# A change to a kernel

A Trainium2 kernel in raw Bass. Each change is traced through the code before it is run; then its result is given, and at the end why.

## The inputs

From the reference program:

~~~python
kernel_name = 'mk_dlrm_tower_d1_rec_r8_3a2b06'
~~~

The reference program's inputs, by name, type and shape:

~~~text
r_dense_features: float32 [512, 128]
ids: int32 [512, 26]
tbl_0: float32 [1000, 128]
tbl_1: float32 [12500, 128]
tbl_2: float32 [1250, 128]
tbl_3: float32 [1000, 128]
tbl_4: float32 [12500, 128]
tbl_5: float32 [1250, 128]
tbl_6: float32 [1000, 128]
tbl_7: float32 [125000, 128]
tbl_8: float32 [12500, 128]
tbl_9: float32 [1250, 128]
tbl_10: float32 [1250, 128]
tbl_11: float32 [1250, 128]
tbl_12: float32 [1250, 128]
tbl_13: float32 [12500, 128]
tbl_14: float32 [1250, 128]
tbl_15: float32 [1250, 128]
tbl_16: float32 [12500, 128]
tbl_17: float32 [12500, 128]
tbl_18: float32 [1000, 128]
tbl_19: float32 [1250, 128]
tbl_20: float32 [12500, 128]
tbl_21: float32 [1000, 128]
tbl_22: float32 [1250, 128]
tbl_23: float32 [12500, 128]
tbl_24: float32 [1000, 128]
tbl_25: float32 [1250, 128]
W_top1: float32 [607, 512]
b_top1: float32 [512]
W_top2: float32 [512, 256]
b_top2: float32 [256]
W_top3: float32 [256, 1]
~~~

## The kernel

This version passes the check below.

~~~python
import numpy as np
import concourse.bass as bass
from concourse import mybir
from contextlib import ExitStack
FP32 = mybir.dt.float32
FP32R = mybir.dt.float32r
INT32 = mybir.dt.int32
UINT32 = mybir.dt.uint32
ACT = mybir.ActivationFunctionType
ALU = mybir.AluOpType
P = 128
B = 512
D = 128
TABLE_ROWS = [1000, 12500, 1250, 1000, 12500, 1250, 1000, 125000, 12500, 1250, 1250, 1250, 1250,
              12500, 1250, 1250, 12500, 12500, 1000, 1250, 12500, 1000, 1250, 12500, 1000, 1250]
TABLES = len(TABLE_ROWS)
N = TABLES + 1
NPAD = 32
H1, H2 = 512, 256
F1, F2 = H1 // P, H2 // P
PAIRS = N * (N - 1) // 2
TILES = B // P
QUADS = P // NPAD
LOOKUPS = 6
BY_SIZE = sorted(range(TABLES), key=lambda f: TABLE_ROWS[f])
LOOKED_UP = BY_SIZE[:LOOKUPS]
GATHERED = sorted(BY_SIZE[LOOKUPS:])
SLOT_FEATURES = [f + 1 for f in LOOKED_UP] + [0] + [f + 1 for f in GATHERED]
DENSE_SLOT = LOOKUPS
FILL = 4
HALF = (N - 1) // 2
VECS = HALF + 1
VEC_SLOTS = -(-VECS // QUADS)
FILLS = -(-(N - LOOKUPS) // FILL)
FILL_SLOTS = [range(max(LOOKUPS, N - FILL * (FILLS - k)), N - FILL * (FILLS - k - 1)) for k in range(FILLS)]
GROUP = P // NPAD
GROUPS = P // GROUP
BANK = 512
ROUND_BANKS = 2
GROUPS_PER_BANK = BANK // (GROUP * N)
ROUND = ROUND_BANKS * GROUPS_PER_BANK
ROUNDS = GROUPS // ROUND
CHUNKS = [-(-TABLE_ROWS[f] // P) for f in LOOKED_UP]
CHUNKS_MAX = max(CHUNKS)
CHUNK_BASE = [sum(CHUNKS[:u]) for u in range(LOOKUPS + 1)]
TABLE_BUFS = 3
ONEHOTS = 12
LOOKUP_PS = 2
ACT_QUADS = 1
ACT_CHUNKS = 2
def dve_chunks(u):
    n = CHUNKS[u] - ACT_CHUNKS
    return [range(0, n // 2), range(n // 2, n)]
def ring_runs(first, end):
    seam = -(-first // ONEHOTS) * ONEHOTS
    return [(first, seam), (seam, end)] if first < seam < end else [(first, end)]
def chunk_rows(u, c):
    full = CHUNKS[u] - 1
    return P if c < full else TABLE_ROWS[LOOKED_UP[u]] - full * P
def chunk_row_ids():
    p = np.arange(P)
    columns = [p * (CHUNKS[u] - 1) + c if c < CHUNKS[u] - 1 else p + P * c
               for u in range(LOOKUPS) for c in range(CHUNKS[u])]
    return np.stack(columns, axis=1).astype(np.float32)
def pair_row(a, b):
    a, b = min(a, b), max(a, b)
    return D + a * N - a * (a + 1) // 2 + (b - a - 1)
def interaction_rows():
    rows = np.full((P, VEC_SLOTS), D + PAIRS + D)
    for t in range(VECS):
        for m in range(N):
            n = t if t < HALF and t < m <= t + HALF else t + HALF
            if m != n and m != t and (t < HALF or m < HALF):
                rows[(t % QUADS) * NPAD + m, t // QUADS] = pair_row(SLOT_FEATURES[n], SLOT_FEATURES[m])
    return rows
def dlrm_tower(nc, dense, ids, lookup_ids, row_ids, tables, w1_pairs, w1_dense, w2, w3, b1, b2,
               ident, low_mask, out):
    ctx = ExitStack()
    with ctx:
        def sb(name, shape, dt=FP32):
            return ctx.enter_context(nc.sbuf_tensor(name, shape, dt))
        def pb(name, shape):
            return ctx.enter_context(nc.psum_tensor(name, shape, FP32))
        def sem(name):
            return ctx.enter_context(nc.semaphore(name))
        ids_sb = sb("ids_sb", [P, TILES, TABLES], INT32)
        dense_sb = sb("dense_sb", [P, TILES, D])
        rows_sb = sb("rows_sb", [P, TILES, len(GATHERED), D])
        table_sb = sb("table_sb", [P, TABLE_BUFS, CHUNKS_MAX, D])
        lookup_ids_sb = sb("lookup_ids_sb", [P, TABLE_BUFS, B], INT32)
        high_sb = sb("high_sb", [P, 2, CHUNKS_MAX, D], FP32R)
        low_sb = sb("low_sb", [P, 2, CHUNKS_MAX, D], FP32R)
        row_ids_sb = sb("row_ids_sb", [P, CHUNK_BASE[LOOKUPS]])
        onehot_sb = sb("onehot_sb", [P, ONEHOTS, B], FP32R)
        distance_sb = sb("distance_sb", [P, ACT_CHUNKS, B])
        ident_sb = sb("ident_sb", [P, P])
        mask_sb = sb("mask_sb", [P, HALF], INT32)
        w1p_sb = sb("w1p_sb", [P, VEC_SLOTS, H1])
        w1d_sb = sb("w1d_sb", [P, 2, H1])
        w2_sb = sb("w2_sb", [P, F1, H2])
        w3_sb = sb("w3_sb", [P, F2])
        b1_sb = sb("b1_sb", [P, F1])
        b2_sb = sb("b2_sb", [P, F2])
        feats = sb("feats", [P, B, NPAD])
        vecs = sb("vecs", [P, 2, VECS, GROUPS])
        pairs = sb("pairs", [P, VEC_SLOTS, B])
        h1_sb = sb("h1_sb", [P, F1, P])
        h2_sb = sb("h2_sb", [P, F2, P])
        y_sb = sb("y_sb", [1, B])
        turn_ps = [pb(f"turn_ps{i}", [P, FILL, P]) for i in range(2)]
        gram_ps = [pb(f"gram_ps{i}", [P, ROUND_BANKS, BANK]) for i in range(2)]
        ids_ps = gram_ps[1]
        h1_ps = pb("h1_ps", [P, F1, P])
        tail_ps = pb("tail_ps", [P, BANK])
        h2_ps = tail_ps[:, 0:H2].rearrange("p (f b) -> p f b", f=F2)
        y_ps = tail_ps[0:1, H2:H2 + P]
        ids_loaded = sem("ids_loaded")
        ident_loaded = sem("ident_loaded")
        dense_loaded = sem("dense_loaded")
        mask_loaded = sem("mask_loaded")
        row_ids_loaded = sem("row_ids_loaded")
        lookup_ids_loaded = [sem(f"lookup_ids_loaded{u}") for u in range(LOOKUPS)]
        table_loaded = [sem(f"table_loaded{u}") for u in range(LOOKUPS)]
        w1p_loaded = sem("w1p_loaded")
        w1d_loaded = sem("w1d_loaded")
        w2_loaded = sem("w2_loaded")
        small_loaded = sem("small_loaded")
        rows_gathered = [[sem(f"rows_gathered{t}_{k}") for k in range(FILLS)] for t in range(TILES)]
        ids_in_psum = sem("ids_in_psum")
        high_split = sem("high_split")
        low_split = sem("low_split")
        distance_made = sem("distance_made")
        onehot_dve = sem("onehot_dve")
        onehot_act = sem("onehot_act")
        chunk_used = sem("chunk_used")
        slots_zeroed = sem("slots_zeroed")
        w1d_summed = sem("w1d_summed")
        turned = sem("turned")
        copied_act = sem("copied_act")
        copied_dve = sem("copied_dve")
        gram_done = sem("gram_done")
        high_taken = sem("high_taken")
        low_taken = sem("low_taken")
        placed_act = sem("placed_act")
        placed_dve = sem("placed_dve")
        h1_done = sem("h1_done")
        h1_relu = sem("h1_relu")
        h2_done = sem("h2_done")
        h2_relu = sem("h2_relu")
        y_done = sem("y_done")
        y_copied = sem("y_copied")
        y_stored = sem("y_stored")
        plan = []
        for u in range(max(LOOKUPS, FILLS)):
            if u < LOOKUPS:
                plan.append(("lookup", u, 0, "act"))
            if u < FILLS:
                plan.append(("turn", 0, u, "act"))
        first_tile_fills = len(plan)
        for tile in range(1, TILES):
            for k in range(FILLS):
                plan.append(("turn", tile, k, "act" if k % 2 else "dve"))
        copied = {"act": copied_act, "dve": copied_dve}
        def plan_index(tile, k):
            return first_tile_fills + (tile - 1) * FILLS + k
        def copies(i, engine):
            return sum(p[3] == engine for p in plan[:i])
        def wait_copied(engine, i):
            for name, copied_by in copied.items():
                if copies(i, name):
                    engine.wait_ge(copied_by, copies(i, name))
        def wait_filled(engine, i):
            kind, u, _, _ = plan[i]
            if kind == "lookup":
                engine.wait_ge(chunk_used, CHUNK_BASE[u + 1])
            else:
                engine.wait_ge(turned, sum(p[0] == "turn" for p in plan[:i + 1]))
        block = ctx.enter_context(nc.Block())
        @block.sync
        def _(sp):
            def load_lookup(u):
                at, table, full = u % TABLE_BUFS, tables[LOOKED_UP[u]], CHUNKS[u] - 1
                if u >= TABLE_BUFS:
                    sp.wait_ge(onehot_act, ACT_CHUNKS * (u - TABLE_BUFS + 1))
                    sp.wait_ge(low_split, u - TABLE_BUFS + 1)
                sp.dma_start(lookup_ids_sb[:, at, :], lookup_ids[u:u + 1, :].to_broadcast([P, B])).then_inc(
                    lookup_ids_loaded[u], 16)
                sp.dma_start(table_sb[:, at, 0:full, :], table[0:full * P, :].rearrange(
                    "(p c) d -> p c d", c=full)).then_inc(table_loaded[u], 16)
                sp.dma_start(table_sb[0:chunk_rows(u, full), at, full, :],
                             table[full * P:, :]).then_inc(table_loaded[u], 16)
            sp.dma_start(ids_sb[:, :, :], ids).then_inc(ids_loaded, 16)
            sp.dma_start(row_ids_sb[:, :], row_ids).then_inc(row_ids_loaded, 16)
            load_lookup(0)
            sp.dma_start(ident_sb[:, :], ident).then_inc(ident_loaded, 16)
            sp.dma_start(dense_sb[:, :, :], dense).then_inc(dense_loaded, 16)
            for u in range(1, TABLE_BUFS):
                load_lookup(u)
            sp.dma_start(mask_sb[:, :], low_mask).then_inc(mask_loaded, 16)
            sp.dma_start(w1d_sb[:, :, :], w1_dense).then_inc(w1d_loaded, 16)
            sp.dma_start(b1_sb[:, :], b1).then_inc(small_loaded, 16)
            sp.dma_start(b2_sb[:, :], b2).then_inc(small_loaded, 16)
            sp.dma_start(w3_sb[:, :], w3).then_inc(small_loaded, 16)
            for u in range(TABLE_BUFS, LOOKUPS):
                load_lookup(u)
            sp.dma_start(w1p_sb[:, :, :], w1_pairs).then_inc(w1p_loaded, 16)
            sp.dma_start(w2_sb[:, :, :], w2).then_inc(w2_loaded, 16)
            sp.wait_ge(y_copied, TILES)
            sp.dma_start(out, y_sb[:, :]).then_inc(y_stored, 16)
            sp.wait_ge(y_stored, 16)
        @block.gpsimd
        def _(pool):
            pool.wait_ge(ids_loaded, 16)
            for tile in range(TILES):
                for k in range(FILLS):
                    for slot in FILL_SLOTS[k]:
                        if slot != DENSE_SLOT:
                            f = SLOT_FEATURES[slot] - 1
                            pool.indirect_dma_start(
                                out=rows_sb[:, tile, GATHERED.index(f), :], out_offset=None, in_=tables[f],
                                in_offset=bass.IndirectOffsetOnAxis(
                                    ids_sb[:, tile, f:f + 1].bitcast(UINT32), 0),
                            ).then_inc(rows_gathered[tile][k], 16)
        @block.tensor
        def _(pe):
            def fill(i):
                kind, tile, k, _ = plan[i]
                if i >= 2:
                    engine = plan[i - 2][3]
                    pe.wait_ge(copied[engine], copies(i - 1, engine))
                if kind == "lookup":
                    lookup(tile, turn_ps[i % 2][:, :, :].rearrange("p n b -> p (n b)"))
                else:
                    transposes(tile, k, turn_ps[i % 2])
            def transposes(tile, k, bank):
                if tile == 0 and k == 0:
                    pe.wait_ge(ident_loaded, 16)
                    pe.wait_ge(dense_loaded, 16)
                if gathers := sum(slot != DENSE_SLOT for slot in FILL_SLOTS[k]):
                    pe.wait_ge(rows_gathered[tile][k], 16 * gathers)
                for n, slot in enumerate(FILL_SLOTS[k]):
                    rows = dense_sb[:, tile, :] if slot == DENSE_SLOT else \
                        rows_sb[:, tile, slot - DENSE_SLOT - 1, :]
                    last = nc.tensor.transpose(bank[:, n, :], rows, ident_sb[:, :])
                last.then_inc(turned, 1)
            def lookup(u, bank):
                pe.wait_ge(high_split, u + 1)
                pe.wait_ge(low_split, u + 1)
                for c in range(CHUNKS[u]):
                    for part, chunks in enumerate(dve_chunks(u)):
                        if c == chunks[0]:
                            pe.wait_ge(onehot_dve, 2 * u + part + 1)
                    if c >= CHUNKS[u] - ACT_CHUNKS:
                        pe.wait_ge(onehot_act, ACT_CHUNKS * (u + 1) - (CHUNKS[u] - 1 - c))
                    rows = chunk_rows(u, c)
                    picked = onehot_sb[0:rows, (CHUNK_BASE[u] + c) % ONEHOTS, :]
                    nc.tensor.matmul(bank, high_sb[0:rows, u % 2, c, :], picked, start=c == 0, stop=False)
                    nc.tensor.matmul(bank, low_sb[0:rows, u % 2, c, :], picked,
                                     start=False, stop=c == CHUNKS[u] - 1).then_inc(chunk_used, 1)
            def gram_round(tile, r):
                i = tile * ROUNDS + r
                if i >= 2:
                    pe.wait_ge(low_taken, i - 1)
                for g in range(ROUND):
                    b = tile * P + (r * ROUND + g) * GROUP
                    c = g % GROUPS_PER_BANK * GROUP * N
                    last = nc.tensor.matmul(
                        gram_ps[i % 2][:, g // GROUPS_PER_BANK, c:c + GROUP * N],
                        feats[:, b:b + GROUP, :], feats[:, b:b + GROUP, 0:N], start=True, stop=True)
                last.then_inc(gram_done, 1)
            def layer1(tile):
                cols = slice(tile * P, (tile + 1) * P)
                if tile == 0:
                    pe.wait_ge(w1p_loaded, 16)
                    pe.wait_ge(w1d_summed, 1)
                else:
                    pe.wait_ge(h1_relu, F1 * tile)
                pe.wait_ge(placed_dve, (tile + 1) * ROUNDS)
                pe.wait_ge(placed_act, (tile + 1) * ROUNDS)
                for f in range(F1):
                    fs = slice(f * P, (f + 1) * P)
                    nc.tensor.matmul(h1_ps[:, f, :], w1d_sb[:, 0, fs], feats[:, cols, DENSE_SLOT],
                                     start=True, stop=False)
                    for s in range(VEC_SLOTS):
                        k = min(QUADS, VECS - s * QUADS) * NPAD
                        last = nc.tensor.matmul(h1_ps[:, f, :], w1p_sb[0:k, s, fs], pairs[0:k, s, cols],
                                                start=False, stop=s == VEC_SLOTS - 1)
                last.then_inc(h1_done, 1)
            def layer2(tile):
                if tile == 0:
                    pe.wait_ge(w2_loaded, 16)
                else:
                    pe.wait_ge(h2_relu, tile)
                    pe.wait_ge(y_copied, tile)
                for c in range(F2):
                    for f in range(F1):
                        if c == 0:
                            pe.wait_ge(h1_relu, F1 * tile + f + 1)
                        last = nc.tensor.matmul(h2_ps[:, c, :], w2_sb[:, f, c * P:(c + 1) * P], h1_sb[:, f, :],
                                                start=f == 0, stop=f == F1 - 1)
                last.then_inc(h2_done, 1)
            def layer3(tile):
                pe.wait_ge(h2_relu, tile + 1)
                if tile == 0:
                    pe.wait_ge(small_loaded, 48)
                for c in range(F2):
                    last = nc.tensor.matmul(y_ps, w3_sb[:, c:c + 1], h2_sb[:, c, :],
                                            start=c == 0, stop=c == F2 - 1)
                last.then_inc(y_done, 1)
            for i in range(first_tile_fills):
                fill(i)
            pe.wait_ge(slots_zeroed, 1)
            mlp = [layer1, layer2, layer3]
            for tile in range(TILES):
                wait_copied(pe, plan_index(tile + 1, 0))
                for r in range(max(ROUNDS, FILLS)):
                    if r < ROUNDS:
                        gram_round(tile, r)
                    if tile > 0 and r < len(mlp):
                        mlp[r](tile - 1)
                    if tile + 1 < TILES and r < FILLS:
                        fill(plan_index(tile + 1, r))
            for layer in mlp:
                layer(TILES - 1)
        def copy_fill(copy, i):
            kind, tile, k, _ = plan[i]
            if kind == "lookup":
                return copy(feats[:, :, tile], turn_ps[i % 2][:, :, :].rearrange("p n b -> p (n b)"))
            slots = FILL_SLOTS[k]
            return copy(feats[:, tile * P:(tile + 1) * P, slots.start:slots.stop].rearrange("p b n -> p n b"),
                        turn_ps[i % 2][:, 0:len(slots), :])
        def gram_columns(i, quad, first, count):
            at = gram_ps[i % 2][quad * NPAD:(quad + 1) * NPAD, :, 0:GROUPS_PER_BANK * GROUP * N]
            at = at.rearrange("p k (g c) -> p k g c", c=GROUP * N)
            return at[:, :, :, quad * N + first:quad * N + first + count]
        def vec_places(i, quad, last):
            tile, r = divmod(i, ROUNDS)
            at = vecs[quad * NPAD:(quad + 1) * NPAD, tile % 2, 0:last, r * ROUND:(r + 1) * ROUND]
            return at.rearrange("p t (k g) -> p k g t", k=ROUND_BANKS)
        def place(copy, placed, tile, r, quads):
            b = tile * P + r * ROUND * GROUP
            for to in quads:
                slots = len(range(to, VECS, QUADS))
                for q in range(QUADS):
                    last = copy(pairs[to * NPAD:(to + 1) * NPAD, 0:slots, b + q:b + ROUND * GROUP:GROUP],
                                vecs[q * NPAD:(q + 1) * NPAD, tile % 2, to:VECS:QUADS, r * ROUND:(r + 1) * ROUND])
            last.then_inc(placed, 1)
        @block.scalar
        def _(act):
            def fill(i):
                if plan[i][3] == "act":
                    wait_filled(act, i)
                    copy_fill(nc.scalar.copy, i).then_inc(copied_act, 1)
            def prepare(u):
                at, full, rest = u % TABLE_BUFS, CHUNKS[u] - 1, chunk_rows(u, CHUNKS[u] - 1)
                act.wait_ge(lookup_ids_loaded[u], 16)
                if u >= LOOKUP_PS:
                    act.wait_ge(onehot_dve, 2 * (u - LOOKUP_PS + 1))
                nc.scalar.copy(ids_ps[:, u % LOOKUP_PS, :], lookup_ids_sb[:, at, :]).then_inc(ids_in_psum, 1)
                act.wait_ge(table_loaded[u], 32)
                if u >= 2:
                    act.wait_ge(chunk_used, CHUNK_BASE[u - 1])
                nc.scalar.copy(high_sb[:, u % 2, 0:full, :], table_sb[:, at, 0:full, :])
                nc.scalar.copy(high_sb[0:rest, u % 2, full, :], table_sb[0:rest, at, full, :]).then_inc(high_split, 1)
                if u == 0:
                    act.wait_ge(row_ids_loaded, 16)
                for s in range(ACT_CHUNKS):
                    c = CHUNKS[u] - ACT_CHUNKS + s
                    row = CHUNK_BASE[u] + c
                    nc.scalar.activation(distance_sb[:, s, :], lookup_ids_sb[:, at, :], ACT.Abs,
                                         bias=row_ids_sb[:, row:row + 1], scale=-1.0).then_inc(distance_made, 1)
                    act.wait_ge(distance_made, u * ACT_CHUNKS + s + 1)
                    if row >= ONEHOTS:
                        act.wait_ge(chunk_used, row - ONEHOTS + 1)
                    nc.scalar.activation(onehot_sb[:, row % ONEHOTS, :], distance_sb[:, s, :], ACT.Relu,
                                         bias=1.0, scale=-1.0).then_inc(onehot_act, 1)
            def take_high(tile, r):
                i = tile * ROUNDS + r
                act.wait_ge(gram_done, i + 1)
                if r == 0 and tile >= 2:
                    act.wait_ge(placed_dve, (tile - 1) * ROUNDS)
                for q in range(QUADS):
                    last = nc.scalar.copy(vec_places(i, q, VECS), gram_columns(i, q, HALF, VECS))
                last.then_inc(high_taken, 1)
            def place_part(tile, r):
                act.wait_ge(low_taken, tile * ROUNDS + r + 1)
                place(nc.scalar.copy, placed_act, tile, r, range(QUADS - ACT_QUADS, QUADS))
            def copy_y(tile):
                act.wait_ge(y_done, tile + 1)
                nc.scalar.copy(y_sb[:, tile * P:(tile + 1) * P], y_ps).then_inc(y_copied, 1)
            prepare(0)
            prepare(1)
            for i in range(first_tile_fills):
                fill(i)
                if plan[i][0] == "lookup" and plan[i][1] + 2 < LOOKUPS:
                    prepare(plan[i][1] + 2)
            for tile in range(TILES):
                for r in range(max(ROUNDS, FILLS)):
                    if r < ROUNDS:
                        take_high(tile, r)
                    if 0 < r <= ROUNDS:
                        place_part(tile, r - 1)
                    if tile > 0 and r == 2:
                        copy_y(tile - 1)
                    if tile + 1 < TILES and r < FILLS:
                        fill(plan_index(tile + 1, r))
            copy_y(TILES - 1)
        @block.vector
        def _(dve):
            def fill(i):
                if plan[i][3] == "dve":
                    wait_filled(dve, i)
                    copy_fill(nc.vector.tensor_copy, i).then_inc(copied_dve, 1)
            def prepare(u):
                at, full, rest = u % TABLE_BUFS, CHUNKS[u] - 1, chunk_rows(u, CHUNKS[u] - 1)
                dve.wait_ge(ids_in_psum, u + 1)
                for part, chunks in enumerate(dve_chunks(u)):
                    first, end = CHUNK_BASE[u] + chunks[0], CHUNK_BASE[u] + chunks[-1] + 1
                    if end > ONEHOTS:
                        dve.wait_ge(chunk_used, end - ONEHOTS)
                    for a, b in ring_runs(first, end):
                        shape = [P, b - a, B]
                        last = nc.vector.tensor_tensor(
                            onehot_sb[:, a % ONEHOTS:a % ONEHOTS + b - a, :],
                            ids_ps[:, u % LOOKUP_PS, :].unsqueeze(1).to_broadcast(shape),
                            row_ids_sb[:, a:b].unsqueeze(2).to_broadcast(shape), ALU.is_equal)
                    last.then_inc(onehot_dve, 1)
                    if part == 0:
                        dve.wait_ge(high_split, u + 1)
                        nc.vector.tensor_tensor(low_sb[:, u % 2, 0:full, :], table_sb[:, at, 0:full, :],
                                                high_sb[:, u % 2, 0:full, :].bitcast(FP32), ALU.subtract)
                        nc.vector.tensor_tensor(low_sb[0:rest, u % 2, full, :], table_sb[0:rest, at, full, :],
                                                high_sb[0:rest, u % 2, full, :].bitcast(FP32),
                                                ALU.subtract).then_inc(low_split, 1)
            def take_low(tile, r):
                i = tile * ROUNDS + r
                dve.wait_ge(high_taken, i + 1)
                for q in range(QUADS):
                    where = mask_sb[q * NPAD:(q + 1) * NPAD, :].unsqueeze(1).unsqueeze(1)
                    where = where.to_broadcast([NPAD, ROUND_BANKS, GROUPS_PER_BANK, HALF])
                    last = nc.vector.copy_predicated(vec_places(i, q, HALF), where,
                                                     gram_columns(i, q, 0, HALF))
                last.then_inc(low_taken, 1)
            def place_part(tile, r):
                dve.wait_ge(low_taken, tile * ROUNDS + r + 1)
                place(nc.vector.tensor_copy, placed_dve, tile, r, range(QUADS - ACT_QUADS))
            def relu1(tile):
                dve.wait_ge(h1_done, tile + 1)
                if tile == 0:
                    dve.wait_ge(small_loaded, 48)
                else:
                    dve.wait_ge(h2_done, tile)
                for f in range(F1):
                    nc.vector.tensor_scalar(h1_sb[:, f, :], h1_ps[:, f, :], b1_sb[:, f:f + 1], 0.0,
                                            ALU.add, ALU.max).then_inc(h1_relu, 1)
            def relu2(tile):
                dve.wait_ge(h2_done, tile + 1)
                if tile > 0:
                    dve.wait_ge(y_done, tile)
                for c in range(F2):
                    last = nc.vector.tensor_scalar(h2_sb[:, c, :], h2_ps[:, c, :], b2_sb[:, c:c + 1], 0.0,
                                                   ALU.add, ALU.max)
                last.then_inc(h2_relu, 1)
            nc.vector.memset(feats[:, :, N:NPAD], 0.0).then_inc(slots_zeroed, 1)
            dve.wait_ge(row_ids_loaded, 16)
            for u in range(LOOKUPS):
                prepare(u)
            dve.wait_ge(w1d_loaded, 16)
            nc.vector.tensor_tensor(w1d_sb[:, 0, :], w1d_sb[:, 0, :], w1d_sb[:, 1, :], ALU.add).then_inc(w1d_summed, 1)
            dve.wait_ge(mask_loaded, 16)
            for tile in range(TILES):
                for r in range(max(ROUNDS, FILLS)):
                    if r < ROUNDS:
                        take_low(tile, r)
                        place_part(tile, r)
                    if tile > 0 and r == 0:
                        relu1(tile - 1)
                    if tile > 0 and r == 1:
                        relu2(tile - 1)
                    if tile + 1 < TILES and r < FILLS:
                        fill(plan_index(tile + 1, r))
            relu1(TILES - 1)
            relu2(TILES - 1)
def kernel(**inputs):
    import concourse.bacc as bacc
    from concourse.bass_utils import run_bass_kernel_spmd
    host = {name: np.asarray(a) for name, a in inputs.items()}
    w1 = host["W_top1"]
    w1_padded = np.concatenate([w1, np.zeros((1, H1), w1.dtype)])
    m = np.arange(P)[:, None] % NPAD
    t = np.arange(HALF)[None, :]
    split = lambda a, parts: np.ascontiguousarray(a.reshape(parts, P, -1).transpose(1, 0, 2))
    arrays = {
        "dense": split(host["r_dense_features"], TILES),
        "ids": split(host["ids"], TILES),
        "lookup_ids": np.ascontiguousarray(host["ids"][:, LOOKED_UP].T),
        "row_ids": chunk_row_ids(),
        "w1_pairs": w1_padded[interaction_rows()],
        "w1_dense": np.ascontiguousarray(np.stack([w1[:D], w1[D + PAIRS:]], axis=1)),
        "w2": split(host["W_top2"], F1),
        "w3": np.ascontiguousarray(host["W_top3"].reshape(F2, P).T),
        "b1": np.ascontiguousarray(host["b_top1"].reshape(F1, P).T),
        "b2": np.ascontiguousarray(host["b_top2"].reshape(F2, P).T),
        "ident": np.eye(P, dtype=np.float32),
        "low_mask": ((m > t) & (m <= t + HALF)).astype(np.int32),
    }
    for f in range(TABLES):
        arrays[f"tbl_{f}"] = np.ascontiguousarray(host[f"tbl_{f}"])
    nc = bacc.Bacc("TRN2", target_bir_lowering=False, num_devices=1)
    aps = {name: nc.dram_tensor(f"in_{name}", a.shape, mybir.dt.from_np(a.dtype), kind="ExternalInput").ap()
           for name, a in arrays.items()}
    out = nc.dram_tensor("y", (1, B), FP32, kind="ExternalOutput").ap()
    tables = [aps.pop(f"tbl_{f}") for f in range(TABLES)]
    dlrm_tower(nc, tables=tables, out=out, **aps)
    result = run_bass_kernel_spmd(nc, [{f"in_{name}": a for name, a in arrays.items()}], core_ids=[0])
    return result.results[0]["y"].reshape(B, 1)
~~~

## The check

Each version is built for the chip and then run in the instruction-level simulator with its race detector on. The run must end, and the outputs must be finite and agree with the reference within bounds. A version can fail by a data race, a semaphore race, a deadlock, NaN or inf, wrong values, a read of memory that it has not written, or a refusal by the build. The simulator fills memory that was never written with NaN and refuses most reads of bytes that still belong to an earlier tile.

## Change 1, to the kernel above

~~~diff
--- before.py
+++ after.py
@@ -21,7 +21,8 @@
 PAIRS = N * (N - 1) // 2
 TILES = B // P
 QUADS = P // NPAD
-LOOKUPS = 6
+LOOKUP_FROM = [0, 0, 0, 0, 1, 1, 1, 1]
+LOOKUPS = len(LOOKUP_FROM)
 BY_SIZE = sorted(range(TABLES), key=lambda f: TABLE_ROWS[f])
 LOOKED_UP = BY_SIZE[:LOOKUPS]
 GATHERED = sorted(BY_SIZE[LOOKUPS:])
@@ -31,8 +32,13 @@
 HALF = (N - 1) // 2
 VECS = HALF + 1
 VEC_SLOTS = -(-VECS // QUADS)
-FILLS = -(-(N - LOOKUPS) // FILL)
-FILL_SLOTS = [range(max(LOOKUPS, N - FILL * (FILLS - k)), N - FILL * (FILLS - k - 1)) for k in range(FILLS)]
+def gathered_slots(tile):
+    return range(sum(first <= tile for first in LOOKUP_FROM), N)
+def turn_fills(tile):
+    slots = gathered_slots(tile)
+    n = -(-len(slots) // FILL)
+    return [range(max(slots.start, N - FILL * (n - k)), N - FILL * (n - k - 1)) for k in range(n)]
+GATHERS = [(tile, slot) for tile in range(TILES) for slot in gathered_slots(tile) if slot != DENSE_SLOT]
 GROUP = P // NPAD
 GROUPS = P // GROUP
 BANK = 512
@@ -73,6 +79,41 @@
             if m != n and m != t and (t < HALF or m < HALF):
                 rows[(t % QUADS) * NPAD + m, t // QUADS] = pair_row(SLOT_FEATURES[n], SLOT_FEATURES[m])
     return rows
+def schedule():
+    steps = [("prepare", 0), ("prepare", 1)]
+    def lookup(u):
+        if u < LOOKUPS:
+            steps.append(("lookup", u))
+            if u + 2 < LOOKUPS:
+                steps.append(("prepare", u + 2))
+    first = LOOKUP_FROM.count(0)
+    for k in range(max(first, len(turn_fills(0)))):
+        if k < first:
+            lookup(k)
+        if k < len(turn_fills(0)):
+            steps.append(("turn", 0, k))
+    for tile in range(TILES - 1):
+        mlp = [["layer1", "relu1"], ["layer2", "relu2"], ["layer3", "copy_y"]] if tile > 0 else []
+        fills = len(turn_fills(tile + 1))
+        for r in range(max(ROUNDS, fills)):
+            if r < ROUNDS:
+                steps.append(("gram", tile, r))
+            if r < len(mlp):
+                steps += [(kind, tile - 1) for kind in mlp[r]]
+            if tile == 0:
+                lookup(first + r)
+            if r == ROUNDS - 1:
+                steps.append(("last_place", tile))
+            if r < fills - 1:
+                steps.append(("turn", tile + 1, r))
+        if tile == TILES - 2:
+            steps += [("layer1", tile), ("relu1", tile)]
+        steps.append(("turn", tile + 1, fills - 1))
+    steps += [("gram", TILES - 1, r) for r in range(ROUNDS)]
+    steps += [("layer2", TILES - 2), ("last_place", TILES - 1), ("relu2", TILES - 2)]
+    steps += [("layer1", TILES - 1), ("layer3", TILES - 2), ("copy_y", TILES - 2)]
+    steps += [(kind, TILES - 1) for kind in ("relu1", "layer2", "relu2", "layer3", "copy_y")]
+    return steps
 def dlrm_tower(nc, dense, ids, lookup_ids, row_ids, tables, w1_pairs, w1_dense, w2, w3, b1, b2,
                ident, low_mask, out):
     ctx = ExitStack()
@@ -85,7 +126,7 @@
             return ctx.enter_context(nc.semaphore(name))
         ids_sb = sb("ids_sb", [P, TILES, TABLES], INT32)
         dense_sb = sb("dense_sb", [P, TILES, D])
-        rows_sb = sb("rows_sb", [P, TILES, len(GATHERED), D])
+        rows_sb = sb("rows_sb", [P, len(GATHERS), D])
         table_sb = sb("table_sb", [P, TABLE_BUFS, CHUNKS_MAX, D])
         lookup_ids_sb = sb("lookup_ids_sb", [P, TABLE_BUFS, B], INT32)
         high_sb = sb("high_sb", [P, 2, CHUNKS_MAX, D], FP32R)
@@ -109,11 +150,11 @@
         y_sb = sb("y_sb", [1, B])
         turn_ps = [pb(f"turn_ps{i}", [P, FILL, P]) for i in range(2)]
         gram_ps = [pb(f"gram_ps{i}", [P, ROUND_BANKS, BANK]) for i in range(2)]
-        ids_ps = gram_ps[1]
         h1_ps = pb("h1_ps", [P, F1, P])
         tail_ps = pb("tail_ps", [P, BANK])
         h2_ps = tail_ps[:, 0:H2].rearrange("p (f b) -> p f b", f=F2)
         y_ps = tail_ps[0:1, H2:H2 + P]
+        ids_ps = [h1_ps[:, :, :].rearrange("p f b -> p (f b)"), tail_ps]
         ids_loaded = sem("ids_loaded")
         ident_loaded = sem("ident_loaded")
         dense_loaded = sem("dense_loaded")
@@ -125,7 +166,8 @@
         w1d_loaded = sem("w1d_loaded")
         w2_loaded = sem("w2_loaded")
         small_loaded = sem("small_loaded")
-        rows_gathered = [[sem(f"rows_gathered{t}_{k}") for k in range(FILLS)] for t in range(TILES)]
+        rows_gathered = [[sem(f"rows_gathered{t}_{k}") for k in range(len(turn_fills(t)))]
+                         for t in range(TILES)]
         ids_in_psum = sem("ids_in_psum")
         high_split = sem("high_split")
         low_split = sem("low_split")
@@ -150,31 +192,28 @@
         y_done = sem("y_done")
         y_copied = sem("y_copied")
         y_stored = sem("y_stored")
-        plan = []
-        for u in range(max(LOOKUPS, FILLS)):
-            if u < LOOKUPS:
-                plan.append(("lookup", u, 0, "act"))
-            if u < FILLS:
-                plan.append(("turn", 0, u, "act"))
-        first_tile_fills = len(plan)
-        for tile in range(1, TILES):
-            for k in range(FILLS):
-                plan.append(("turn", tile, k, "act" if k % 2 else "dve"))
+        steps = schedule()
+        fills = [step for step in steps if step[0] in ("lookup", "turn")]
+        def copier(step):
+            if step[0] == "lookup" or step[1] == 0:
+                return "act"
+            return "act" if step[2] % 2 else "dve"
         copied = {"act": copied_act, "dve": copied_dve}
-        def plan_index(tile, k):
-            return first_tile_fills + (tile - 1) * FILLS + k
         def copies(i, engine):
-            return sum(p[3] == engine for p in plan[:i])
+            return sum(copier(step) == engine for step in fills[:i])
         def wait_copied(engine, i):
             for name, copied_by in copied.items():
                 if copies(i, name):
                     engine.wait_ge(copied_by, copies(i, name))
+        def run(own):
+            for kind, *args in steps:
+                if kind in own:
+                    own[kind](*args)
         def wait_filled(engine, i):
-            kind, u, _, _ = plan[i]
-            if kind == "lookup":
-                engine.wait_ge(chunk_used, CHUNK_BASE[u + 1])
+            if fills[i][0] == "lookup":
+                engine.wait_ge(chunk_used, CHUNK_BASE[fills[i][1] + 1])
             else:
-                engine.wait_ge(turned, sum(p[0] == "turn" for p in plan[:i + 1]))
+                engine.wait_ge(turned, sum(kind == "turn" for kind, *_ in fills[:i + 1]))
         block = ctx.enter_context(nc.Block())
         @block.sync
         def _(sp):
@@ -212,38 +251,37 @@
         def _(pool):
             pool.wait_ge(ids_loaded, 16)
             for tile in range(TILES):
-                for k in range(FILLS):
-                    for slot in FILL_SLOTS[k]:
+                for k, slots in enumerate(turn_fills(tile)):
+                    for slot in slots:
                         if slot != DENSE_SLOT:
                             f = SLOT_FEATURES[slot] - 1
                             pool.indirect_dma_start(
-                                out=rows_sb[:, tile, GATHERED.index(f), :], out_offset=None, in_=tables[f],
+                                out=rows_sb[:, GATHERS.index((tile, slot)), :], out_offset=None, in_=tables[f],
                                 in_offset=bass.IndirectOffsetOnAxis(
                                     ids_sb[:, tile, f:f + 1].bitcast(UINT32), 0),
                             ).then_inc(rows_gathered[tile][k], 16)
         @block.tensor
         def _(pe):
-            def fill(i):
-                kind, tile, k, _ = plan[i]
+            def next_bank(step):
+                i = fills.index(step)
                 if i >= 2:
-                    engine = plan[i - 2][3]
+                    engine = copier(fills[i - 2])
                     pe.wait_ge(copied[engine], copies(i - 1, engine))
-                if kind == "lookup":
-                    lookup(tile, turn_ps[i % 2][:, :, :].rearrange("p n b -> p (n b)"))
-                else:
-                    transposes(tile, k, turn_ps[i % 2])
-            def transposes(tile, k, bank):
+                return turn_ps[i % 2]
+            def turn(tile, k):
+                bank, slots = next_bank(("turn", tile, k)), turn_fills(tile)[k]
                 if tile == 0 and k == 0:
                     pe.wait_ge(ident_loaded, 16)
                     pe.wait_ge(dense_loaded, 16)
-                if gathers := sum(slot != DENSE_SLOT for slot in FILL_SLOTS[k]):
+                if gathers := sum(slot != DENSE_SLOT for slot in slots):
                     pe.wait_ge(rows_gathered[tile][k], 16 * gathers)
-                for n, slot in enumerate(FILL_SLOTS[k]):
-                    rows = dense_sb[:, tile, :] if slot == DENSE_SLOT else \
-                        rows_sb[:, tile, slot - DENSE_SLOT - 1, :]
+                for n, slot in enumerate(slots):
+                    rows = dense_sb[:, tile, :] if slot == DENSE_SLOT else rows_sb[:, GATHERS.index((tile, slot)), :]
                     last = nc.tensor.transpose(bank[:, n, :], rows, ident_sb[:, :])
                 last.then_inc(turned, 1)
-            def lookup(u, bank):
+            def lookup(u):
+                cols = slice(LOOKUP_FROM[u] * P, B)
+                bank = next_bank(("lookup", u))[:, :, :].rearrange("p n b -> p (n b)")[:, cols]
                 pe.wait_ge(high_split, u + 1)
                 pe.wait_ge(low_split, u + 1)
                 for c in range(CHUNKS[u]):
@@ -253,12 +291,16 @@
                     if c >= CHUNKS[u] - ACT_CHUNKS:
                         pe.wait_ge(onehot_act, ACT_CHUNKS * (u + 1) - (CHUNKS[u] - 1 - c))
                     rows = chunk_rows(u, c)
-                    picked = onehot_sb[0:rows, (CHUNK_BASE[u] + c) % ONEHOTS, :]
+                    picked = onehot_sb[0:rows, (CHUNK_BASE[u] + c) % ONEHOTS, cols]
                     nc.tensor.matmul(bank, high_sb[0:rows, u % 2, c, :], picked, start=c == 0, stop=False)
                     nc.tensor.matmul(bank, low_sb[0:rows, u % 2, c, :], picked,
                                      start=False, stop=c == CHUNKS[u] - 1).then_inc(chunk_used, 1)
             def gram_round(tile, r):
                 i = tile * ROUNDS + r
+                if i == 0:
+                    pe.wait_ge(slots_zeroed, 1)
+                if r == 0:
+                    wait_copied(pe, 1 + fills.index(("turn", tile, len(turn_fills(tile)) - 1)))
                 if i >= 2:
                     pe.wait_ge(low_taken, i - 1)
                 for g in range(ROUND):
@@ -307,27 +349,15 @@
                     last = nc.tensor.matmul(y_ps, w3_sb[:, c:c + 1], h2_sb[:, c, :],
                                             start=c == 0, stop=c == F2 - 1)
                 last.then_inc(y_done, 1)
-            for i in range(first_tile_fills):
-                fill(i)
-            pe.wait_ge(slots_zeroed, 1)
-            mlp = [layer1, layer2, layer3]
-            for tile in range(TILES):
-                wait_copied(pe, plan_index(tile + 1, 0))
-                for r in range(max(ROUNDS, FILLS)):
-                    if r < ROUNDS:
-                        gram_round(tile, r)
-                    if tile > 0 and r < len(mlp):
-                        mlp[r](tile - 1)
-                    if tile + 1 < TILES and r < FILLS:
-                        fill(plan_index(tile + 1, r))
-            for layer in mlp:
-                layer(TILES - 1)
+            run({"lookup": lookup, "turn": turn, "gram": gram_round,
+                 "layer1": layer1, "layer2": layer2, "layer3": layer3})
         def copy_fill(copy, i):
-            kind, tile, k, _ = plan[i]
+            kind, which, *k = fills[i]
             if kind == "lookup":
-                return copy(feats[:, :, tile], turn_ps[i % 2][:, :, :].rearrange("p n b -> p (n b)"))
-            slots = FILL_SLOTS[k]
-            return copy(feats[:, tile * P:(tile + 1) * P, slots.start:slots.stop].rearrange("p b n -> p n b"),
+                cols = slice(LOOKUP_FROM[which] * P, B)
+                return copy(feats[:, cols, which], turn_ps[i % 2][:, :, :].rearrange("p n b -> p (n b)")[:, cols])
+            slots = turn_fills(which)[k[0]]
+            return copy(feats[:, which * P:(which + 1) * P, slots.start:slots.stop].rearrange("p b n -> p n b"),
                         turn_ps[i % 2][:, 0:len(slots), :])
         def gram_columns(i, quad, first, count):
             at = gram_ps[i % 2][quad * NPAD:(quad + 1) * NPAD, :, 0:GROUPS_PER_BANK * GROUP * N]
@@ -347,16 +377,18 @@
             last.then_inc(placed, 1)
         @block.scalar
         def _(act):
-            def fill(i):
-                if plan[i][3] == "act":
+            def copy_out(*step):
+                if copier(step) == "act":
+                    i = fills.index(step)
                     wait_filled(act, i)
                     copy_fill(nc.scalar.copy, i).then_inc(copied_act, 1)
             def prepare(u):
                 at, full, rest = u % TABLE_BUFS, CHUNKS[u] - 1, chunk_rows(u, CHUNKS[u] - 1)
+                cols = slice(LOOKUP_FROM[u] * P, B)
                 act.wait_ge(lookup_ids_loaded[u], 16)
                 if u >= LOOKUP_PS:
                     act.wait_ge(onehot_dve, 2 * (u - LOOKUP_PS + 1))
-                nc.scalar.copy(ids_ps[:, u % LOOKUP_PS, :], lookup_ids_sb[:, at, :]).then_inc(ids_in_psum, 1)
+                nc.scalar.copy(ids_ps[u % LOOKUP_PS][:, cols], lookup_ids_sb[:, at, cols]).then_inc(ids_in_psum, 1)
                 act.wait_ge(table_loaded[u], 32)
                 if u >= 2:
                     act.wait_ge(chunk_used, CHUNK_BASE[u - 1])
@@ -367,12 +399,12 @@
                 for s in range(ACT_CHUNKS):
                     c = CHUNKS[u] - ACT_CHUNKS + s
                     row = CHUNK_BASE[u] + c
-                    nc.scalar.activation(distance_sb[:, s, :], lookup_ids_sb[:, at, :], ACT.Abs,
+                    nc.scalar.activation(distance_sb[:, s, cols], lookup_ids_sb[:, at, cols], ACT.Abs,
                                          bias=row_ids_sb[:, row:row + 1], scale=-1.0).then_inc(distance_made, 1)
                     act.wait_ge(distance_made, u * ACT_CHUNKS + s + 1)
                     if row >= ONEHOTS:
                         act.wait_ge(chunk_used, row - ONEHOTS + 1)
-                    nc.scalar.activation(onehot_sb[:, row % ONEHOTS, :], distance_sb[:, s, :], ACT.Relu,
+                    nc.scalar.activation(onehot_sb[:, row % ONEHOTS, cols], distance_sb[:, s, cols], ACT.Relu,
                                          bias=1.0, scale=-1.0).then_inc(onehot_act, 1)
             def take_high(tile, r):
                 i = tile * ROUNDS + r
@@ -382,47 +414,37 @@
                 for q in range(QUADS):
                     last = nc.scalar.copy(vec_places(i, q, VECS), gram_columns(i, q, HALF, VECS))
                 last.then_inc(high_taken, 1)
+                if r > 0:
+                    place_part(tile, r - 1)
             def place_part(tile, r):
                 act.wait_ge(low_taken, tile * ROUNDS + r + 1)
                 place(nc.scalar.copy, placed_act, tile, r, range(QUADS - ACT_QUADS, QUADS))
             def copy_y(tile):
                 act.wait_ge(y_done, tile + 1)
                 nc.scalar.copy(y_sb[:, tile * P:(tile + 1) * P], y_ps).then_inc(y_copied, 1)
-            prepare(0)
-            prepare(1)
-            for i in range(first_tile_fills):
-                fill(i)
-                if plan[i][0] == "lookup" and plan[i][1] + 2 < LOOKUPS:
-                    prepare(plan[i][1] + 2)
-            for tile in range(TILES):
-                for r in range(max(ROUNDS, FILLS)):
-                    if r < ROUNDS:
-                        take_high(tile, r)
-                    if 0 < r <= ROUNDS:
-                        place_part(tile, r - 1)
-                    if tile > 0 and r == 2:
-                        copy_y(tile - 1)
-                    if tile + 1 < TILES and r < FILLS:
-                        fill(plan_index(tile + 1, r))
-            copy_y(TILES - 1)
+            run({"prepare": prepare, "lookup": lambda u: copy_out("lookup", u),
+                 "turn": lambda tile, k: copy_out("turn", tile, k), "gram": take_high,
+                 "last_place": lambda tile: place_part(tile, ROUNDS - 1), "copy_y": copy_y})
         @block.vector
         def _(dve):
-            def fill(i):
-                if plan[i][3] == "dve":
+            def copy_out(*step):
+                if copier(step) == "dve":
+                    i = fills.index(step)
                     wait_filled(dve, i)
                     copy_fill(nc.vector.tensor_copy, i).then_inc(copied_dve, 1)
             def prepare(u):
                 at, full, rest = u % TABLE_BUFS, CHUNKS[u] - 1, chunk_rows(u, CHUNKS[u] - 1)
+                cols = slice(LOOKUP_FROM[u] * P, B)
                 dve.wait_ge(ids_in_psum, u + 1)
                 for part, chunks in enumerate(dve_chunks(u)):
                     first, end = CHUNK_BASE[u] + chunks[0], CHUNK_BASE[u] + chunks[-1] + 1
                     if end > ONEHOTS:
                         dve.wait_ge(chunk_used, end - ONEHOTS)
                     for a, b in ring_runs(first, end):
-                        shape = [P, b - a, B]
+                        shape = [P, b - a, B - cols.start]
                         last = nc.vector.tensor_tensor(
-                            onehot_sb[:, a % ONEHOTS:a % ONEHOTS + b - a, :],
-                            ids_ps[:, u % LOOKUP_PS, :].unsqueeze(1).to_broadcast(shape),
+                            onehot_sb[:, a % ONEHOTS:a % ONEHOTS + b - a, cols],
+                            ids_ps[u % LOOKUP_PS][:, cols].unsqueeze(1).to_broadcast(shape),
                             row_ids_sb[:, a:b].unsqueeze(2).to_broadcast(shape), ALU.is_equal)
                     last.then_inc(onehot_dve, 1)
                     if part == 0:
@@ -434,6 +456,11 @@
                                                 ALU.subtract).then_inc(low_split, 1)
             def take_low(tile, r):
                 i = tile * ROUNDS + r
+                if i == 0:
+                    dve.wait_ge(w1d_loaded, 16)
+                    nc.vector.tensor_tensor(w1d_sb[:, 0, :], w1d_sb[:, 0, :], w1d_sb[:, 1, :],
+                                            ALU.add).then_inc(w1d_summed, 1)
+                    dve.wait_ge(mask_loaded, 16)
                 dve.wait_ge(high_taken, i + 1)
                 for q in range(QUADS):
                     where = mask_sb[q * NPAD:(q + 1) * NPAD, :].unsqueeze(1).unsqueeze(1)
@@ -441,8 +468,7 @@
                     last = nc.vector.copy_predicated(vec_places(i, q, HALF), where,
                                                      gram_columns(i, q, 0, HALF))
                 last.then_inc(low_taken, 1)
-            def place_part(tile, r):
-                dve.wait_ge(low_taken, tile * ROUNDS + r + 1)
+                dve.wait_ge(low_taken, i + 1)
                 place(nc.vector.tensor_copy, placed_dve, tile, r, range(QUADS - ACT_QUADS))
             def relu1(tile):
                 dve.wait_ge(h1_done, tile + 1)
@@ -463,24 +489,9 @@
                 last.then_inc(h2_relu, 1)
             nc.vector.memset(feats[:, :, N:NPAD], 0.0).then_inc(slots_zeroed, 1)
             dve.wait_ge(row_ids_loaded, 16)
-            for u in range(LOOKUPS):
-                prepare(u)
-            dve.wait_ge(w1d_loaded, 16)
-            nc.vector.tensor_tensor(w1d_sb[:, 0, :], w1d_sb[:, 0, :], w1d_sb[:, 1, :], ALU.add).then_inc(w1d_summed, 1)
-            dve.wait_ge(mask_loaded, 16)
-            for tile in range(TILES):
-                for r in range(max(ROUNDS, FILLS)):
-                    if r < ROUNDS:
-                        take_low(tile, r)
-                        place_part(tile, r)
-                    if tile > 0 and r == 0:
-                        relu1(tile - 1)
-                    if tile > 0 and r == 1:
-                        relu2(tile - 1)
-                    if tile + 1 < TILES and r < FILLS:
-                        fill(plan_index(tile + 1, r))
-            relu1(TILES - 1)
-            relu2(TILES - 1)
+            run({"prepare": prepare, "lookup": lambda u: copy_out("lookup", u),
+                 "turn": lambda tile, k: copy_out("turn", tile, k), "gram": take_low,
+                 "relu1": relu1, "relu2": relu2})
 def kernel(**inputs):
     import concourse.bacc as bacc
     from concourse.bass_utils import run_bass_kernel_spmd
~~~

### Trace

**1. The diff by hunk.**
- Constants: `LOOKUPS` 6 to 8, with `LOOKUP_FROM` giving each lookup's first tile.
- `turn_fills` and `GATHERS` replace `FILLS`/`FILL_SLOTS`; `rows_sb` becomes `[P, len(GATHERS), D]`.
- `schedule()` gives one step list, and each engine runs its own kinds.
- `ids_ps` moves from `gram_ps[1]` to `h1_ps` and `tail_ps`.
- `rows_gathered` is sized per tile; `plan` becomes `fills` with `copier`.
- PE: `next_bank`, `turn`, `lookup` over `cols`; waits for `slots_zeroed` and copies move into `gram_round`.
- ACT and DVE: `prepare` over `cols`; `place_part` moves into `take_high`/`take_low`, with a `last_place` step; the `w1d` sum and mask wait move into `take_low`.

**2. Numbers.** Six tables have 1000 rows (0, 3, 6, 18, 21, 24); tables 2 and 5 (1250 rows) become lookups 6 and 7. `CHUNKS` is 8 six times, then 10 and 10. `CHUNK_BASE` is 0, 8, 16, 24, 32, 40, 48, 58, 68. The last chunk of u=6 holds 1250−1152 = 98 rows, and `chunk_row_ids` gives it `p + 128*9`. `DENSE_SLOT` is 8, `ROUNDS` is 4, `VEC_SLOTS` is 4.
Tile 0 gathers slots 4..26: fills [4-6], [7-10], [11-14], [15-18], [19-22], [23-26]. Later tiles take [8-10], [11-14] and so on, five fills. `GATHERS` has 22 + 3·18 = 76 entries; the dense slot never reaches `GATHERS.index`, since the conditional selects `dense_sb` first.

**3. Does SBUF still hold it?** Bytes per partition: ids 416, dense 2048, rows 38912, table 15360, lookup ids 6144, high and low 20480, row ids 272, onehot 24576, distance 4096, ident 512, mask 52, w1p 8192, w1d 4096, w2 4096, w3/b1/b2 32, feats 65536, vecs 3584, pairs 8192, h1 2048, h2 1024, y 2048. The sum is 211716. Rounding the small tensors to 32 bytes adds about 92, giving 211808. The Trainium skill's SBUF page puts usable space at about 208 KiB, 212992. Roughly 1.2 KB remains: tight, but it fits. PSUM stays at 2 + 4 + 1 + 1 = 8 banks.

**4. Step order.** P0, P1, L0, P2, T00, L1, P3, T01, L2, P4, T02, L3, P5, T03, T04, T05. Then G00, L4, P6, T10; G01, L5, P7, T11; G02, L6, T12; G03, L7, last_place(0), T13; finally T14. Fill indices: T05=9, L4=10, T10=11, L5=12, T11=13, L6=14, T12=15, L7=16. All engines take the same order, so the `copied` and `turned` counts agree with `fills`.

**5. Can prepare(6) hang, since it now sits between gram rounds?** DVE needs `chunk_used` 52−12 = 40, then 56−12 = 44. ACT rows 56 and 57 need 45 and 46. Those counts arise inside L5 on PE. PE first passes T10 (waits ACT's copy of T05), G01 (i=1, no `low_taken` wait), then L5 (waits ACT's copy of L4). ACT copies L4 before P6. L5's one-hots come from P5, already behind both engines. PE advances, so P6 ends.

**6. And prepare(7)?** DVE needs 50 and 54; ACT needs 48, 55, 56; the later ones lie in L6. Before L6, PE passes T11 (waits DVE's copy of T10, issued before P7), G02 (`low_taken` 1, from G00) and L6's bank wait (ACT's copy of L5, before P7). L6's inputs are P6. Its ring runs are (58,60), (60,62), then (62,66), landing in slots 10-11, 0-1, 2-5. No cycle. L7 next waits for the L6 copy on ACT, which precedes G03 there.

**7. Does SP feed these?** `load_lookup(7)` waits `onehot_act` 2·5 = 10 and `low_split` 5, both from prepare(4), after which buffer 1 has no readers. Mask and w1d are issued before the waiting loads, so `take_low(0,0)` gets them. `w1p` follows load 7, which P4 releases, well ahead of layer1(0).

**8. Are `h1_ps` and `tail_ps` free when the MLP writes them?** The last id copies use `ids_ps[0]` for u=6 and `ids_ps[1]` for u=7. DVE reads both before `onehot_dve` reaches 16. PE waits `pe.wait_ge(onehot_dve, 2 * u + part + 1)`, which is 16 for u=7, part 1. L7 precedes layer1(0) and layer2(0) on PE. ACT's rewrite by u+2 waits `onehot_dve` 2(u−1). The two ids sit in separate banks, so ACT writing one while DVE reads the other meets no collision rule. DVE takes one PSUM tensor and one SBUF tensor, which is legal.

**9. Does a partial lookup leave unwritten data?** For u=4..7, matmul, ids, distance, one-hot and copy all use `cols` 128:512, so stale or NaN columns 0..127 are never read. L4's `start` on chunk 0 clears its bank; its two matmuls per chunk then accumulate over 384 columns. `feats[:, 0:128, 4:8]` comes from T00 and T01. G00 waits copies through T05, plus `slots_zeroed`. G10 waits copies through T14, hence every lookup. While tile 0's grams run, lookup copies write only columns from 128 on; ACT and DVE copies there use different slots.

**10. Are high/low and ring reuses ordered?** P6 rewrites index 0 after `chunk_used` 40, the end of L4. DVE's low write follows `high_split` 7, behind that wait. P7 waits 48, the end of L5. Both hold.

**11. Placement.** `take_high(tile, r)` then `place_part(tile, r-1)` waits `low_taken` for a round DVE can finish without later ACT work. `last_place(0)` waits 4; DVE's G03 needs only `high_taken` 4, which ACT gave before L7's copy. For tile 3, `take_high(3,0)` waits `placed_dve` 8. `take_low` keeps `dve.wait_ge(low_taken, i + 1)` before its place.

**12. Tail.** After tile 2's rounds: layer1(2) waits `h1_relu` 8 and placed 12, all earlier. relu1(2) waits `h1_done` 3 and `h2_done` 2. T34's DVE copy follows and releases G30. Then layer2(2) needs `y_copied` 2 (tile 2, r=2). relu2(2) waits `h2_done` 3. layer1(3) waits `h1_relu` 12 and placed 16; DVE places before relu2(2), ACT at `last_place(3)`. layer3(2), copy_y(2), relu1(3) (`h2_done` 3), layer2(3) (`y_copied` 3) follow in a workable order.

**13. Removed waits.** The PE `slots_zeroed` and per-tile copy waits reappear in `gram_round`; `w1d_summed` is still incremented, before layer1(0). `ident_loaded` and `dense_loaded` are waited for at T00, the first transpose.

**14. Weighing.** No hang, race or stale read was found. The riskiest new access is layer1(0) writing the bank that held lookup ids; it is closed by `pe.wait_ge(onehot_dve, 2 * u + part + 1)` in L7. The remaining doubt is the narrow SBUF margin. The forecast is a pass.

Verdict before the run: it passes the check (chance of passing: 86 in 100).

### Result

The version deadlocked.

~~~text
DeadlockException: Deadlock detected!
simulate(): machine quiescent with 9 timeline(s) still parked — deadlock:
  Core 0: PE waits for ACT, ACT waits for PE.
  Core 0: PE is stuck at I-455 (EventSemaphore, just before kernel.py:280): copied_act (Sem156) is 7 and must be >= 8. ACT I-1060 (TensorCopy, kernel.py:360) would add 1, but comes 4 instructions after I-1054, where ACT is stuck; 12 more instructions would add to it.
  Core 0: ACT is stuck at I-1054 (Activation, kernel.py:407): chunk_used (Sem152) is 32 and must be >= 35. PE I-475 (Matmult, kernel.py:296) would add 1, but comes 17 instructions after I-455, where PE is stuck; 35 more instructions would add to it.
  Core 0: DVE is stuck at I-1335 (TensorTensor, kernel.py:445): chunk_used (Sem152) is 32 and must be >= 34. PE I-475 (Matmult, kernel.py:296) would add 1, but comes 17 instructions after I-455, where PE is stuck; 35 more instructions would add to it.
  Core 0: PL is stuck at I-1715 (EventSemaphore, just after kernel.py:258): barrier_Pool_Activation_PE_DVE_SP_gather (Sem96) is 0 and must be >= 4. ACT I-1706 (Drain, just after kernel.py:424) would add 1, but comes 174 instructions after I-1054, where ACT is stuck; 3 more instructions would add to it.
  Core 0: SP is stuck at I-98 (DMACopy, kernel.py:248): y_copied (Sem168) is 0 and must b
~~~

## Trying a fix

PE has stopped before T05, fill 9, whose bank needs T03's copy, the eighth on `copied_act`. ACT has made seven copies and sits in P5, which `schedule()` emits right after L3. P5's first ACT row is 40+6 = 46, so it waits for `chunk_used` 46-12+1 = 35; DVE's part ends at 46 and waits for 34. L0 to L3 give only 32, and the rest comes from L4, behind T05 on PE. With `LOOKUP_FROM`, three turns and G00 now separate L3 from L4; step 5 took P5 as done. P5 must follow the tile-0 copies that PE needs before L4. After the turn loop it does, with all lookups left in place. P2 to P4, P6 and P7 have no such copy between them and the next lookup. The message's SP line is cut.

~~~diff
--- before.py
+++ after.py
@@ -85,5 +85,5 @@
         if u < LOOKUPS:
             steps.append(("lookup", u))
-            if u + 2 < LOOKUPS:
+            if u + 2 < LOOKUPS and u + 1 != first:
                 steps.append(("prepare", u + 2))
     first = LOOKUP_FROM.count(0)
@@ -93,4 +93,5 @@
         if k < len(turn_fills(0)):
             steps.append(("turn", 0, k))
+    steps.append(("prepare", first + 1))
     for tile in range(TILES - 1):
         mlp = [["layer1", "relu1"], ["layer2", "relu2"], ["layer3", "copy_y"]] if tile > 0 else []
~~~

ACT now copies T03, T04 and T05 before P5, so PE passes T05 and G00 and reaches L4, whose inputs are P4's. L4 supplies counts 34, 35 and 36, and P5 ends before either engine takes G00. Fill indices, semaphore totals and memory stay unchanged. P6 and P7 recount without a cycle. The risk is a later fault the deadlock hid, in the partial lookups, the shared id banks or the reordered tail; the recount finds none. Chance of passing: 90 in 100.

The patched version passed the check.

The passing run bears out that P5's place caused the deadlock. The patch cures it: P5 keeps its waits and all eight lookups stay. It was not run on a chip. Given up is that P5 may start before the copies of T03 to T05; as in change 1's order, `take_high(0, 0)` queues behind P5, which needs part of L4. By the code, P5 could also go directly after L4. The tries' numbers recount correctly.

## Why change 1 failed

A prepare may stand ahead of a copy on ACT only if PE can supply the prepare's ring count without that copy. The rule comes from the ring waits in `prepare` and the bank wait in `next_bank`, with each engine running its steps in order.

In the passing kernel the plan ran L3, T03, L4. L4 was fill 8, and its bank wait asked only for the copies through L3, all ahead of `prepare(5)`.

A chip would hang too: the Trainium skill's architecture page gives each engine its own instruction stream, synchronised only by semaphores, and these waits are unsatisfiable.

The trace in hindsight. Step 5 went wrong. It tested `prepare(6)` and took its predecessor for granted: "L5's one-hots come from P5, already behind both engines." No step computed the waits of P5. Step 4 had already printed "L3, P5, T03, T04, T05. Then G00, L4", and step 2's list puts `CHUNK_BASE[5]` at 40. Lookup 4 supplies counts 33 to 40, so setting P5's ring waits beside T05's wait on the copy of T03 would have shown the cycle.

Step 14's "No hang" falls with this. The orders found in steps 6, 11 and 12 concern what comes after P5; the failing run never reached them, and the patched version ran through them and passed.

Two smaller slips do not bear on the fault. In step 8, ACT's rewrite by u+2 waits for `onehot_dve` 2(u+1), not 2(u−1). In step 5, the count 40 is reached at the end of L4, not inside L5.

To carry over. When a schedule is reordered around a ring buffer, compute the ring wait for every item, above all the one at the seam between two loops, and check that its producer can issue before the copies queued behind that wait.
